# A change to a kernel

A Trainium2 kernel in raw Bass. Each change is traced through the code before it is run; then its result is given, and at the end why.

## The inputs

From the reference program:

~~~python
kernel_name = 'mk_gps_d1_gnn_r8_d618f6'
~~~

The reference program's inputs, by name, type and shape:

~~~text
x: float32 [6250, 256]
src: int32 [200000]
dst: int32 [200000]
edge_weight: float32 [200000]
L0_gnn_W_self: float32 [256, 256]
L0_gnn_W_neighbor: float32 [256, 256]
L0_gnn_bias: float32 [256]
L0_mix_w_qkv: float32 [1536, 256]
L0_mix_w_out: float32 [256, 512]
L0_mix_b_out: float32 [256]
L0_ffn_Wg: float32 [8, 256]
L0_ffn_bg: float32 [8]
L0_ffn_W1: float32 [8, 1024, 256]
L0_ffn_b1: float32 [8, 1024]
L0_ffn_W2: float32 [8, 256, 1024]
L0_ffn_b2: float32 [8, 256]
~~~

## The kernel

This version passes the check below. Parts that the changes do not touch are left out, as marked.

~~~python
import numpy as np
import concourse.bass as bass
from concourse import mybir
# ... lines 4 to 9 stand in the diff
P = 128
NODES = 6250
TILES = -(-NODES // P)
ROWS = TILES * P
D = 256
KD = D // P
EDGES = 200000
GT = 8
RING = 4
# ... lines 19 to 38 stand in the diff
INNER = HEADS * DH
PAIRS = INNER // P
E, H = 8, 1024
HJ = H // P
TOPK = 2
SLOT_TILES = 2 * -(-((ROWS * TOPK + E * (P - 1)) // P) // 2)
# ... lines 45 to 50 left out
INV = 7
# ... lines 52 to 62 left out
        self.tensor, self.at = tensor, 0
    def take(self, *shape, dtype=F32):
        n = int(np.prod(shape))
        view = self.tensor[:, self.at:self.at + n]
        self.at += n
        if dtype != F32:
            view = view.bitcast(dtype)
        if len(shape) == 2:
            view = view.rearrange("p (a b) -> p a b", a=shape[0])
        elif len(shape) == 3:
            view = view.rearrange("p (a b c) -> p a b c", a=shape[0], b=shape[1])
        return view
# ... lines 75 to 77 left out
def over_tiles(eng, body, ring=2):
# ... lines 79 to 84 left out
def over_tiles_lagged(eng, head, both, tail, ring=2):
# ... lines 86 to 99 left out
class Steps:
    def __init__(self, eng, s):
        self.eng, self.s, self.n = eng, s, 0
    def __call__(self, ins):
        ins.then_inc(self.s, 1)
        self.n += 1
        self.eng.wait_ge(self.s, self.n)
def graph_layer(nc, x, src, dst, dst_fwd, dst_rev, ew, w_self, w_nb, gnn_bias, w_q, w_kv, w_o, b_out, w_g, b_g, w_1, b_1, w_2, b_2, out):
    ctx = ExitStack()
    with ctx:
        def sb(name, shape, dt=F32):
            return ctx.enter_context(nc.sbuf_tensor(name, shape, dt))
        def ps(name, cols):
            return ctx.enter_context(nc.psum_tensor(name, [P, cols], F32))
        def sem(name):
            return ctx.enter_context(nc.semaphore(name))
        support_d = nc.dram_tensor("support_d", (ROWS, D), F32).ap()
        xnT_d = nc.dram_tensor("xnT_d", (TILES, P, D), F32).ap()
        xn2_d = nc.dram_tensor("xn2_d", (ROWS, D), F32).ap()
        rows = lambda t: t.rearrange("(t p) d -> p t d", p=P)
        ident = sb("ident", [P, P])
# ... lines 121 to 127 stand in the diff
        xn = sb("xn", [P, DEEP, D])
        xT = sb("xT", [P, 2, KD, P])
        sup = sb("sup", [P, 2, D])
        bias = sb("bias", [P, D])
        bias2 = sb("bias2", [P, D])
        st = sb("st", [P, TILES, 6])
        lnv = sb("lnv", [P, 6, TILES])
        mean, var, rstd, tmpa, tmpb, std = (lnv[:, i, :] for i in range(6))
        gtab = sb("gtab", [1, 2 * (GROUPS + 1)], I32)
# ... lines 137 to 143 stand in the diff
        gidx = sb("gidx", [P, 2], I32)
        sidx = sb("sidx", [P, 2], I32)
        rown = sb("rown", [P, 1])
# ... lines 147 to 149 left out
        b1T = sb("b1T", [P, E * HJ])
        big = sb("big", [P, 2 * E * HJ * D])
        accs = sb("accs", [P, TILES * D])
# ... lines 153 to 160 stand in the diff
        S = early.take(GT, P)
        wkv = early.take(KD, 2 * INNER)
# ... lines 163 to 183 stand in the diff
        gmax = early.take(GROUPS)
        gcol = early.take(4)
        grow = early.take(8, GROUPS)
        rrow = early.take(3, ROUNDS)
        assert early.at <= at_A
        early.at = at_A
        dfwd = early.take(CHUNKJ * P, dtype=I32)
        drev = early.take(CHUNKJ * P, dtype=I32)
        early.at = at_A
# ... lines 193 to 205 left out
        early.at = KEPT
# ... lines 207 to 211 left out
        dots = early.take(PAIRS, P)
        assert early.at == big.shape[1], early.at
        R = R_[:, :].rearrange("p (r n) -> p r n", n=RCOLS)
        L = xn[:, :, :].rearrange("p a d -> p (a d)")[:, 0:2 * UNROLL * P].rearrange("p (u q) -> p u q", q=P)
        apart = [v.rearrange("p (u q) -> p u q", q=P)[:, 0:UNROLL, :] for v in (
            sup[:, :, :].rearrange("p a d -> p (a d)"), xT[:, :, :, :].rearrange("p a k q -> p (a k q)"))]
        GH = GROUPS // 2
        psA = [ps(f"psA{i}", 512) for i in range(2)]
        psBB = ctx.enter_context(nc.psum_tensor("psBB", [P, 2, 512], F32))
        psB = [psBB[:, i, :] for i in range(2)]
        psC = [ps(f"psC{i}", 512) for i in range(2)]
        psD = ps("psD", 512)
        psE = ps("psE", 512)
        passed = sem("passed")
        def wait_apart(eng, *waits):
            for w, v in waits:
                wait(eng, w, v)
            if any(not isinstance(v, int) for _, v in waits):
# ... lines 230 to 247 stand in the diff
            return v.rearrange("p k n -> p (k n)")
        def per_head(v):
# ... lines 250 to 259 left out
        x_in = [sem(f"x_in{c}") for c in range(7)]
        e_in, w_in, b_in, ed_in = sem("e_in"), sem("w_in"), sem("b_in"), sem("ed_in")
        k_done, k_more = sem("k_done"), sem("k_more")
# ... lines 263 to 269 left out
        with nc.Block() as block:
            @block.sync
            def _(sp):
# ... lines 273 to 280 left out
                def store(c):
# ... lines 282 to 285 left out
                    sp.dma_start(support_d[bass.ds(c.t * P, P), :], sup[:, c.s, :]).then_inc(sup_out[c.s], 16)
# ... lines 287 to 291 left out
            def _(pool):
                nc.gpsimd.memset(ident[:, :], 0.0).then_inc(k_done, 1)
                nc.gpsimd.memset(before[:, :], 1.0).then_inc(k_done, 1)
                nc.gpsimd.memset(ones[:, :], 1.0).then_inc(k_done, 1)
                nc.gpsimd.memset(epsc[:, :], EPS).then_inc(k_done, 1)
                nc.gpsimd.iota(iota_i[:, :], pattern=[[1, P]], base=0, channel_multiplier=0).then_inc(k_done, 1)
                pool.wait_ge(k_done, 5)
                nc.gpsimd.affine_select(out=ident[:, :], in_=ident[:, :], compare_op=ALU.not_equal, fill=1.0,
                                        base=0, pattern=[[-1, P]], channel_multiplier=1).then_inc(k_done, 1)
# ... lines 301 to 331 stand in the diff
                    wait_apart(act,
                               (xn_read, c.t + 3),
                               (xT_out[c.s], c.uses * 16),
                               (sup_mm, c.t + 1))
                    nc.scalar.activation(flat(xT[:, c.s, :, :]), psA[c.s][:, 0:D], ACT.Copy).then_inc(xT_ready, 1)
# ... lines 337 to 345 left out
                over_tiles_lagged(act, evacuate, both, take_support)
# ... lines 347 to 360 stand in the diff
                dve.wait_ge(rng_T, 1)
                r = psB[0][0:GH, :].rearrange("g (q p) -> g q p", q=4)
                step(nc.vector.tensor_reduce(gcol[0:GH, 0:2], r[:, 0:2, :], AX.X, ALU.min))
# ... lines 364 to 370 stand in the diff
                rmax, rscan, rall = (rrow[0:1, i, :] for i in range(3))
                step(nc.vector.tensor_reduce(rmax, hi.rearrange("p (r s) -> p r s", s=RING), AX.X, ALU.max))
# ... lines 373 to 404 left out
                def norm(c):
                    dve.wait_ge(xn_read, c.t + 1)
                    nc.vector.tensor_scalar(xn[:, c.s, :], acc[:, c.t, :], mean[:, bass.ds(c.t, 1)],
                                            rstd[:, bass.ds(c.t, 1)], ALU.subtract, ALU.mult).then_inc(xn_ready, 1)
                    nc.vector.tensor_tensor(acc[:, c.t, :], acc[:, c.t, :], bias[:, :], ALU.add).then_inc(v1c, 1)
# ... lines 410 to 416 stand in the diff
                for q, v in enumerate((gmin, gmin, gmax, gmax)):
                    half = v[:, (q % 2) * GH:(q % 2 + 1) * GH]
                    last = nc.tensor.transpose(psB[0][0:GH, q * P:(q + 1) * P], half, ident[:, :])
# ... lines 420 to 443 left out
                over_tiles_lagged(pe, turn, both, support)
# ... lines 445 to 467 stand in the diff
                sp.dma_start(wkv, w_kv.rearrange("(k p) d -> p k d", p=P)).then_inc(kw_in, 16)
                def load_x(kt):
# ... lines 470 to 481 stand in the diff
            @block.gpsimd
            def _(pool):
                r0 = pool.value_load(r0tab[0:1, 0:1], min_val=0, max_val=ROUNDS - LIGHT_LEAST)
                HALF = RING * GT // 2
# ... lines 486 to 503 stand in the diff
                                   (group_used, i * RING + s + 1))
                        for t in range(GT):
                            nc.gpsimd.indirect_dma_start(
# ... lines 507 to 541 stand in the diff
                               (kv_mm, kt + 2),
                               (v2k, kt * 2 + 1))
                    for c in range(2):
                        nc.scalar.activation(sq[:, c * INNER:(c + 1) * INNER], psA[c][:, :], ACT.Square).then_inc(kv_sq, 1)
                def root(kt):
                    wait_apart(act, (v2k, kt * 2 + 2))
# ... lines 548 to 580 stand in the diff
                step(nc.vector.tensor_reduce(low(cmin), by_chunk(drev), AX.X, ALU.min))
# ... lines 582 to 596 stand in the diff
                    row = crow[0:1, i, 0:CHUNKP]
# ... lines 598 to 612 left out
                f, c, turns, scan, tmp = (wrow[0:1, i, :] for i in range(5))
# ... lines 614 to 642 left out
                dve.sem_inc(v2k, 1)
                dve.sem_inc(kv_w, 1)
                dve.wait_ge(dots_mm, 1)
                r0 = dve.value_load(r0tab[0:1, 0:1], min_val=0, max_val=ROUNDS - LIGHT_LEAST)
                block_before = dve.alloc_register("block_before")
                dve.reg_mov(block_before, 0)
                def add_sum(n1):
                    b = within(dve.snap(block_before), 0, TILES - 1)
# ... lines 651 to 691 stand in the diff
                               (dots_mm, kt + 1))
                    for c in range(2):
                        nc.vector.tensor_tensor(
                            per_head(kvn[:, c * INNER:(c + 1) * INNER]), per_head(psA[c][:, :]),
# ... lines 696 to 731 stand in the diff
                                            ident[0:CHUNKP, 0:CHUNKP], start=True, stop=True)
# ... lines 733 to 738 left out
                pe.wait_ge(counts, 1)
                for out_, v in ((psD, below), (psE, above)):
                    for j in range(CHUNKJ):
                        last = nc.tensor.matmul(out_[0:1, 0:WINDOWS], ones[0:CHUNKP, 0:1], v[0:CHUNKP, j, :],
# ... lines 743 to 778 stand in the diff
                               (kvn_ready, kt * 2 + 1))
                    for c in range(2):
                        for k in range(KD):
                            last = nc.tensor.matmul(psA[c][:, :], xk[:, k, :], wkv[:, k, c * INNER:(c + 1) * INNER],
# ... lines 783 to 825 stand in the diff
        xl_in = [sem(f"xl_in{s}") for s in range(2)]
        x1_mm, x1_add = sem("x1_mm"), sem("x1_add")
        stats3, std3, x1_out = sem("stats3"), sem("std3"), sem("x1_out")
        xn3_ready, xn3_read, xT3_ready, gate_mm = (sem(n) for n in ("xn3_ready", "xn3_read", "xT3_ready", "gate_mm"))
        gap, gap_exp, chosen, counted = (sem(n) for n in ("gap", "gap_exp", "chosen", "counted"))
        xn2_out = [sem(f"xn2_out{s}") for s in range(DEEP)]
        ew_in, b2_in, tok_ready, dummy_ready = sem("ew_in"), sem("b2_in"), sem("tok_ready"), sem("dummy_ready")
        places, inv_ready, inv_ph, inv_mm = (sem(n) for n in ("places", "inv_ready", "inv_ph", "inv_mm"))
        inv_L_ready = sem("inv_L_ready")
        route = Arena(accs)
        TE = (TILES, E)
        lg, eq, cand, one1, one2, lg2, both_, ta, tb, exc, slot = (route.take(*TE) for _ in range(11))
        m1, m2, i1, gapv, gexp, den = (route.take(TILES) for _ in range(6))
        te, tc, td, base = (route.take(E) for _ in range(4))
# ... lines 840 to 847 left out
        inv.at = max(inv.at, route.at)
        prob, tok1 = inv.take(TOPK, TILES), inv.take(TOPK, TILES)
        hi, lo = inv.take(TOPK, TILES), inv.take(TOPK, TILES)
# ... lines 851 to 1276 left out
    def padded(v, n, value=0):
# ... lines 1278 to 1308 left out
~~~

## The check

Each version is built for the chip and then run in the instruction-level simulator with its race detector on. The run must end, and the outputs must be finite and agree with the reference within bounds. A version can fail by a data race, a semaphore race, a deadlock, NaN or inf, wrong values, a read of memory that it has not written, or a refusal by the build. The simulator fills memory that was never written with NaN and refuses most reads of bytes that still belong to an earlier tile.

## Change 1, to the kernel above

~~~diff
--- before.py
+++ after.py
@@ -4,6 +4,7 @@
 from contextlib import ExitStack
 F32 = mybir.dt.float32
 I32 = mybir.dt.int32
+I16 = mybir.dt.int16
 ALU = mybir.AluOpType
 ACT = mybir.ActivationFunctionType
 AX = mybir.AxisListType
@@ -19,20 +20,25 @@
 GROUPS = RING * -(-EDGES // (P * GT * RING))
 ECOLS = GROUPS * GT
 ROUNDS = GROUPS // RING
-HEAVY = 6
+HEAVY = 5
 WIDE = 4
 WINDOWS = HEAVY * P // WIDE
 PER_BLOCK = P // WIDE
-STEPS = 4
-PER_STEP = PER_BLOCK // STEPS
+PER_TURN = 4
+TURNS = PER_BLOCK // PER_TURN
+GROUPS_TURN = 3
+GROUPS_BLOCK = GROUPS_TURN * TURNS + 2
+KV_BLOCK = TURNS + 1
+KV_TAIL = TILES - HEAVY * KV_BLOCK
 RCOLS = TILES * WIDE
 UNROLL = 3
 CHUNKP = 98
 CHUNKJ = ECOLS // CHUNKP
 assert CHUNKP * CHUNKJ == ECOLS
-LIGHT_LEAST = HEAVY * (STEPS + 1) + 1
+LIGHT_LEAST = -(-(HEAVY * GROUPS_BLOCK + KV_TAIL + 1) // RING)
 STREAM = 7
-assert TILES % STREAM == 0 and TILES == HEAVY * 2 * STEPS + 1
+MASK = 2 ** 20 - 1
+assert TILES % STREAM == 0 and KV_TAIL > 0
 NKEY = TILES * P
 assert ROUNDS % 2 == 1
 HEADS, DH = 8, 64
@@ -121,7 +127,6 @@
         iota = sb("iota", [P, P])
         ones = sb("ones", [P, P])
         before = sb("before", [P, P])
-        blockno = sb("blockno", [P, TILES])
         iota8 = sb("iota8", [P, E])
         iota_i = sb("iota_i", [P, P], I32)
         epsc = sb("epsc", [P, 1])
@@ -137,7 +142,8 @@
         r0tab = sb("r0tab", [1, 1], I32)
         wtab = sb("wtab", [1, 2 * (WINDOWS + 2)], I32)
         zeros = sb("zeros", [P, 1])
-        R_ = sb("R_", [P, 2 * 2 * UNROLL * RCOLS])
+        R_ = sb("R_", [P, 2 * UNROLL * RCOLS])
+        sup_s_ = sb("sup_s_", [P, 3 * D])
         slot_tok = sb("slot_tok", [P, SLOT_TILES + AHEAD], I32)
         slot_out = sb("slot_out", [P, SLOT_TILES], I32)
         slot_p = sb("slot_p", [P, SLOT_TILES])
@@ -153,8 +159,7 @@
         acc = accs[:, :].rearrange("p (t d) -> p t d", d=D)
         early = Arena(big)
         srcs = early.take(ECOLS + 2 * GT, dtype=I32)
-        dloc = early.take(ECOLS)
-        dblk = early.take(ECOLS)
+        dstf = early.take(ECOLS)
         wts = early.take(ECOLS + UNROLL)
         key = early.take(ECOLS + UNROLL)
         nlo = early.take(ECOLS + UNROLL)
@@ -163,21 +168,19 @@
         sq = early.take(2 * INNER)
         kvn = early.take(2 * INNER)
         idxs = early.take(RING * GT, dtype=I32)
-        wm = early.take(GT)
         kvs = early.take(3, 2 * HEADS)
         xk = early.take(KD, P)
         wmean = early.take(KD, 2 * HEADS)
-        wshift = early.take(WINDOWS)
-        iw = early.take(2, RCOLS)
-        iw_base = early.take(RCOLS)
         wfirst = early.take(WINDOWS + 1)
-        sup_s = early.take(STREAM, D)
+        nodes = early.take(TILES * P // 2).bitcast(I16)
+        sup_more = early.take(STREAM - 3, D)
+        sup_s = [sup_s_[:, s * D:(s + 1) * D] for s in range(3)] + [sup_more[:, s, :] for s in range(STREAM - 3)]
         at_G = early.at
         G = early.take(RING, GT, D)
         at_A = early.at
         A = early.take(TILES, P)
         assert early.at <= big.shape[1] - PAIRS * P, early.at
-        dsti = key[:, 0:ECOLS].bitcast(I32)
+        dsti = nlo[:, 0:ECOLS].bitcast(I32)
         early.at = at_G
         wn = early.take(KD, D)
         gmin = early.take(GROUPS)
@@ -230,18 +233,24 @@
                 eng.sem_inc(passed, 1)
         def within(v, low, high):
             return nc.s_assert_within(v, low, high, skip_runtime_bounds_check_because="it follows from the tables")
-        def loaded(eng, words):
+        def loaded(eng, words, *bounds):
             _, values = nc.values_load_multi_w_load_instructions(
-                words, [eng.engine], min_val=0, max_val=2 ** 23)
+                words, [eng.engine], min_val=0, max_val=MASK,
+                skip_runtime_bounds_check_because="the tables hold counts")
             return values
-        def pairs_of(eng, g):
-            first, block0, end = loaded(eng, gtab[0:1, bass.ds(g * 2, 3)])
-            return within(first, 0, GROUPS * TILES), within(block0, 0, TILES - 1), within(end, 1, GROUPS * TILES)
+        def count(eng, v, low, high):
+            return within(eng.snap(v & MASK), low, high)
+        def groups_of(eng, g, n):
+            words = loaded(eng, gtab[0:1, bass.ds(g * 2, 2 * n + 1)])
+            first = [count(eng, v, 0, GROUPS * TILES) for v in words[0::2]]
+            blocks = [within(v, 0, TILES - 1) for v in words[1::2]]
+            return [(first[j], blocks[j], within(first[j + 1], 1, GROUPS * TILES)) for j in range(n)]
         def windows_of(eng, W):
-            pb0, f0, pb1, f1, end0, _, end1 = loaded(eng, wtab[0:1, bass.ds(W * 2, 7)])
+            words = loaded(eng, wtab[0:1, bass.ds(W * 2, 2 * PER_TURN + 3)])
             turns = WINDOWS * ECOLS
-            return [(s, within(a, 0, turns), within(f, 0, ECOLS), within(e, 1, turns))
-                    for s, (a, f, e) in enumerate(((pb0, f0, end0), (pb1, f1, end1)))]
+            begin = [count(eng, v, 0, turns) for v in words[0::2]]
+            return [(j, begin[j], within(words[2 * j + 1], 0, ECOLS), within(begin[j + 2], 1, turns))
+                    for j in range(PER_TURN)]
         def chunk(eng, kk, pb, f, t):
             return within(eng.snap((kk - pb) * UNROLL + f + t), 0, ECOLS + UNROLL - 1)
         def flat(v):
@@ -301,31 +310,27 @@
                 nc.gpsimd.affine_select(out=before[:, :], in_=before[:, :], compare_op=ALU.is_ge, fill=0.0,
                                         base=-1, pattern=[[1, P]], channel_multiplier=-1).then_inc(k_done, 1)
                 nc.gpsimd.tensor_copy(iota[:, :], iota_i[:, :]).then_inc(k_done, 1)
-                nc.gpsimd.tensor_copy(blockno[:, :], iota_i[:, 0:TILES]).then_inc(k_done, 1)
+                pool.wait_ge(k_done, 8)
+                nc.gpsimd.tensor_scalar(iota8[:, :], iota[:, 0:E], -float(E), None, ALU.add).then_inc(k_done, 1)
                 pool.wait_ge(k_done, 9)
-                nc.gpsimd.tensor_scalar(iota8[:, :], iota[:, 0:E], -float(E), None, ALU.add).then_inc(k_done, 1)
-                pool.wait_ge(k_done, 10)
                 nc.gpsimd.iota(wfirst.bitcast(I32), pattern=[[WIDE, WINDOWS + 1]], base=0, channel_multiplier=0).then_inc(k_more, 1)
-                nc.gpsimd.iota(wshift.bitcast(I32), pattern=[[NKEY, HEAVY], [WIDE, PER_BLOCK]], base=0,
-                               channel_multiplier=0).then_inc(k_more, 1)
-                nc.gpsimd.iota(iw_base.bitcast(I32), pattern=[[P, TILES], [1, WIDE]], base=0, channel_multiplier=0).then_inc(k_more, 1)
+                nc.gpsimd.iota(nodes, pattern=[[1, TILES * P]], base=0, channel_multiplier=0).then_inc(k_more, 1)
                 nc.gpsimd.memset(zeros[:, :], 0.0).then_inc(k_more, 1)
                 nc.gpsimd.memset(srcs[:, ECOLS:], 0).then_inc(k_more, 1)
                 nc.gpsimd.memset(wts[:, ECOLS:], 0.0).then_inc(k_more, 1)
                 nc.gpsimd.memset(nlo[:, ECOLS:], 0.0).then_inc(k_more, 1)
+                pool.wait_ge(k_more, 6)
+                nc.gpsimd.tensor_copy(wfirst, wfirst.bitcast(I32)).then_inc(k_more, 1)
                 pool.wait_ge(k_more, 7)
-                for v in (wfirst, wshift, iw_base):
-                    nc.gpsimd.tensor_copy(v, v.bitcast(I32)).then_inc(k_more, 1)
-                pool.wait_ge(k_more, 10)
                 nc.gpsimd.iota(grow[0:1, 7, :].bitcast(I32), pattern=[[1, GROUPS]], base=0, channel_multiplier=0).then_inc(k_more, 1)
-                pool.wait_ge(k_more, 11)
+                pool.wait_ge(k_more, 8)
                 nc.gpsimd.tensor_copy(grow[0:1, 7, :], grow[0:1, 7, :].bitcast(I32)).then_inc(k_more, 1)
             @block.scalar
             def _(act):
                 act.dma_start(bias[:, :], gnn_bias.partition_broadcast(P)).then_inc(b_in, 16)
                 act.dma_start(bias2[:, :], b_out.partition_broadcast(P)).then_inc(b_in, 16)
                 act.sem_inc(xT_ready, 2)
-                act.wait_ge(k_done, 10)
+                act.wait_ge(k_done, 9)
                 act.wait_ge(stats1, 1)
                 nc.scalar.activation(std, var, ACT.Sqrt, bias=epsc[:, :], scale=1.0).then_inc(std1, 1)
                 def evacuate(c):
@@ -347,14 +352,13 @@
             @block.vector
             def _(dve):
                 step = Steps(dve, v1)
-                dve.wait_ge(k_done, 10)
+                dve.wait_ge(k_done, 9)
                 dve.wait_ge(e_in, 16)
-                blk_i, loc_i = dblk.bitcast(I32), dloc.bitcast(I32)
+                blk_i = key[:, 0:ECOLS].bitcast(I32)
                 step(nc.vector.tensor_scalar(blk_i, dsti, 7, None, ALU.arith_shift_right))
-                step(nc.vector.tensor_scalar(loc_i, dsti, P - 1, None, ALU.bitwise_and))
-                step(nc.vector.tensor_copy(dblk, blk_i))
-                step(nc.vector.tensor_copy(dloc, loc_i))
-                by_group = dblk.rearrange("p (g t) -> p g t", t=GT)
+                step(nc.vector.tensor_copy(key[:, 0:ECOLS], blk_i))
+                step(nc.vector.tensor_copy(dstf, dsti))
+                by_group = key[:, 0:ECOLS].rearrange("p (g t) -> p g t", t=GT)
                 step(nc.vector.tensor_reduce(gmin, by_group, AX.X, ALU.min))
                 step(nc.vector.tensor_reduce(gmax, by_group, AX.X, ALU.max))
                 dve.sem_inc(rng_cols, 1)
@@ -364,7 +368,7 @@
                 step(nc.vector.tensor_reduce(gcol[0:GH, 2:4], r[:, 2:4, :], AX.X, ALU.max))
                 dve.sem_inc(rng_red, 1)
                 dve.wait_ge(rng_row, 1)
-                dve.wait_ge(k_more, 12)
+                dve.wait_ge(k_more, 9)
                 lo, hi, cnt, total, zero, big_ = (grow[0:1, i, :] for i in range(6))
                 step(nc.vector.tensor_copy(lo, psB[1][0:1, 0:GROUPS]))
                 step(nc.vector.tensor_copy(hi, psB[1][0:1, GROUPS:2 * GROUPS]))
@@ -410,7 +414,7 @@
                 over_tiles(dve, norm)
             @block.tensor
             def _(pe):
-                pe.wait_ge(k_done, 10)
+                pe.wait_ge(k_done, 9)
                 pe.sem_inc(xn_read, 2)
                 pe.sem_inc(sup_mm, 2)
                 pe.wait_ge(rng_cols, 1)
@@ -445,23 +449,23 @@
         kw_in, xk_in = sem("kw_in"), sem("xk_in")
         idx_ready = sem("idx_ready")
         gathered = [sem(f"gathered{s}") for s in range(RING)]
-        group_used = sem("group_used")
-        v2, v2k, wm_ready, s_ready, s_used, ps_free = (sem(n) for n in (
-            "v2", "v2k", "wm_ready", "s_ready", "s_used", "ps_free"))
+        landed, group_used = sem("landed"), sem("group_used")
+        v2, v2k, s_ready, s_used, ps_free = (sem(n) for n in (
+            "v2", "v2k", "s_ready", "s_used", "ps_free"))
         kv_w, kv_mm, kv_sq, kv_std, kvn_ready, dots_mm = (sem(n) for n in (
             "kv_w", "kv_mm", "kv_sq", "kv_std", "kvn_ready", "dots_mm"))
         reach, reach_row, reach_excl, reach_col, counts, counts_row, tables = (sem(n) for n in (
             "reach", "reach_row", "reach_excl", "reach_col", "counts", "counts_row", "tables"))
-        iw_ready, abs_ready, l_ready, r_ready, lr_used = ([sem(f"{n}{s}") for s in range(2)] for n in (
-            "iw_ready", "abs_ready", "l_ready", "r_ready", "lr_used"))
+        abs_ready, l_ready, r_ready, lr_used = ([sem(f"{n}{s}") for s in range(2)] for n in (
+            "abs_ready", "l_ready", "r_ready", "lr_used"))
         evicted, applied, apply_added = (sem(n) for n in ("evicted", "applied", "apply_added"))
-        gathered_w = [sem(f"gathered_w{s}") for s in range(2)]
+        summed = [sem(f"summed{s}") for s in range(2)]
         sup_in = [sem(f"sup_in{s}") for s in range(STREAM)]
         sup_used = sem("sup_used")
         part = [p[:, 0:RCOLS] for p in (psD, psE)]
         mark = [p[:, RCOLS:RCOLS + 1] for p in (psD, psE)]
         whole = psC[1][:, 0:D]
-        parts_of = [range(0, 13), range(13, 25), range(25, 37), range(37, TILES)]
+        halves = [range(0, 25), range(25, TILES)]
         with nc.Block() as block:
             @block.sync
             def _(sp):
@@ -470,12 +474,15 @@
                     sp.wait_ge(kv_mm, kt + 1)
                     sp.dma_start(flat(xk), xnT_d[bass.ds(kt, 1), :, :].rearrange("a p d -> (a p) d")).then_inc(xk_in, 16)
                 with sp.Fori(0, HEAVY) as b:
-                    with sp.Fori(0, 2 * STEPS) as j:
-                        load_x(b * (2 * STEPS) + j)
-                    for hi in range(TILES):
-                        sp.wait_ge(sup_used, b * TILES + hi + 1)
-                        sp.dma_start(sup_s[:, hi % STREAM, :], support_d[hi * P:(hi + 1) * P, :]).then_inc(sup_in[hi % STREAM], 16)
-                load_x(TILES - 1)
+                    with sp.Fori(0, KV_BLOCK) as j:
+                        load_x(b * KV_BLOCK + j)
+                    with sp.Fori(0, TILES // STREAM) as h:
+                        for s in range(STREAM):
+                            sp.wait_ge(sup_used, b * TILES + h * STREAM + s + 1)
+                            sp.dma_start(sup_s[s],
+                                         support_d[bass.ds(h * (STREAM * P) + s * P, P), :]).then_inc(sup_in[s], 16)
+                with sp.Fori(HEAVY * KV_BLOCK, TILES) as kt:
+                    load_x(kt)
                 sp.wait_ge(xk_in, 16 * TILES)
                 for s in range(STREAM):
                     sp.wait_ge(sup_in[s], 16 * HEAVY * (TILES // STREAM))
@@ -486,18 +493,14 @@
                 def take_sources(r, h):
                     nc.gpsimd.tensor_copy(idxs[:, h * HALF:(h + 1) * HALF],
                                           srcs[:, bass.ds(r * (RING * GT) + h * HALF, HALF)]).then_inc(idx_ready, 1)
+                def tell_landed(s, value):
+                    pool.wait_ge(gathered[s], value)
+                    pool.sem_inc(landed, 1)
                 def gather_round(i, later):
                     for s in range(RING):
                         if s == 1:
-                            if later:
-                                wait_apart(pool,
-                                           (gathered[2], i * (16 * GT)),
-                                           (gathered[3], i * (16 * GT)))
                             take_sources(within(pool.snap(r0 + i), 0, ROUNDS - 1), 1)
                         if s == 3:
-                            wait_apart(pool,
-                                       (gathered[0], i * (16 * GT) + 16 * GT),
-                                       (gathered[1], i * (16 * GT) + 16 * GT))
                             take_sources(within(pool.snap(r0 + i + 1), 0, ROUNDS), 0)
                         wait_apart(pool,
                                    (idx_ready, i * 2 + s // 2 + 1),
@@ -507,35 +510,39 @@
                                 out=G[:, s, t, :], out_offset=None, in_=support_d,
                                 in_offset=bass.IndirectOffsetOnAxis(ap=idxs[:, s * GT + t:s * GT + t + 1], axis=0),
                             ).then_inc(gathered[s], 16)
+                            if t == GT // 2 and s > 0:
+                                tell_landed(s - 1, i * (16 * GT) + 16 * GT)
+                            elif t == GT // 2 and later:
+                                tell_landed(RING - 1, i * (16 * GT))
                 take_sources(r0, 0)
                 gather_round(0, False)
-                with pool.Fori(1, within(pool.snap(ROUNDS - r0), LIGHT_LEAST, ROUNDS)) as i:
+                rounds = within(pool.snap(pool.snap(ROUNDS - r0) & MASK), LIGHT_LEAST, ROUNDS)
+                with pool.Fori(1, rounds) as i:
                     gather_round(i, True)
+                tell_landed(RING - 1, rounds * (16 * GT))
             @block.scalar
             def _(act):
                 act.wait_ge(tables, 1)
-                def select_source(W, s, pb, f, end):
-                    wait_apart(act, (r_ready[s], pb * UNROLL + 1))
-                    nc.scalar.activation(iw[:, s, :], iw_base, ACT.Identity, bias=wshift[:, bass.ds(W + s, 1)],
-                                         scale=1.0).then_inc(iw_ready[s], 1)
+                def select_source(j, pb, f, end):
+                    s = j % 2
                     with act.Fori(pb, end) as kk:
                         for t in range(UNROLL):
                             c = chunk(act, kk, pb, f, t)
-                            wait_apart(act, (l_ready[s], kk * UNROLL + t + 1))
+                            act.wait_ge(l_ready[s], kk * UNROLL + t + 1)
                             nc.scalar.activation(apart[s][:, t, :], iota[:, :], ACT.Abs, bias=nlo[:, bass.ds(c, 1)],
                                                  scale=1.0).then_inc(abs_ready[s], 1)
                         for t in range(UNROLL):
                             wait_apart(act,
                                        (abs_ready[s], kk * UNROLL + t + 1),
-                                       (lr_used[s], kk * UNROLL + t + 1 + UNROLL))
+                                       (lr_used[s], kk * UNROLL + t + 1))
                             nc.scalar.activation(L[:, s * UNROLL + t, :], apart[s][:, t, :], ACT.Relu, bias=ones[:, 0:1],
                                                  scale=-1.0).then_inc(l_ready[s], 1)
-                def evict(b, W, j, s):
+                def evict(b, j, W, place):
                     wait_apart(act,
-                               (gathered_w[s], W // 2 + 1),
+                               (summed[j % 2], (W + j) // 2 + 1),
                                (applied, b + 1))
-                    at = within(act.snap(j * WIDE + s * WIDE), 0, P - WIDE)
-                    nc.scalar.activation(A[:, :, bass.ds(at, WIDE)], part[s].rearrange("p (h d) -> p h d", d=WIDE),
+                    at = within(act.snap(place * (PER_TURN * WIDE) + j * WIDE), 0, P - WIDE)
+                    nc.scalar.activation(A[:, :, bass.ds(at, WIDE)], part[j % 2].rearrange("p (h d) -> p h d", d=WIDE),
                                          ACT.Copy).then_inc(evicted, 1)
                 def square(kt):
                     wait_apart(act,
@@ -548,33 +555,30 @@
                     nc.scalar.activation(kvs[:, 1, :], kvs[:, 0, :], ACT.Sqrt, bias=epsc[:, :],
                                          scale=1.0 / DH).then_inc(kv_std, 1)
                 with act.Fori(0, HEAVY) as b:
-                    with act.Fori(0, STEPS) as j:
-                        for q in range(PER_STEP // 2):
-                            at = j * PER_STEP + 2 * q
-                            W = b * PER_BLOCK + at
-                            kt = b * (2 * STEPS) + j * 2 + q // 2
-                            two = windows_of(act, W)
-                            select_source(W, *two[0])
-                            if q % 2:
-                                root(kt)
-                            select_source(W, *two[1])
-                            if q % 2 == 0:
-                                square(kt)
-                            for s in range(2):
-                                evict(b, W, at, s)
-                square(TILES - 1)
-                root(TILES - 1)
+                    with act.Fori(0, TURNS) as j:
+                        W = b * PER_BLOCK + j * PER_TURN
+                        kt = b * KV_BLOCK + j
+                        four = windows_of(act, W)
+                        for pair in range(PER_TURN // 2):
+                            select_source(*four[2 * pair])
+                            select_source(*four[2 * pair + 1])
+                            (square, root)[pair](kt)
+                            evict(b, 2 * pair, W, j)
+                            evict(b, 2 * pair + 1, W, j)
+                    square(b * KV_BLOCK + TURNS)
+                    root(b * KV_BLOCK + TURNS)
+                with act.Fori(HEAVY * KV_BLOCK, TILES) as kt:
+                    square(kt)
+                    root(kt)
             @block.vector
             def _(dve):
                 step = Steps(dve, v2)
-                dve.sem_inc(group_used, RING - 1)
                 dve.sem_inc(s_used, GT)
                 for free in (s_ready, ps_free, kvn_ready, apply_added):
                     dve.sem_inc(free, 1)
                 for s in range(2):
-                    dve.sem_inc(r_ready[s], 1)
                     dve.sem_inc(l_ready[s], UNROLL)
-                    dve.sem_inc(lr_used[s], 2 * UNROLL)
+                    dve.sem_inc(lr_used[s], UNROLL)
                 by_chunk = lambda v: v[0:CHUNKP, :].rearrange("p (j e) -> p j e", e=P)
                 low = lambda v: v[0:CHUNKP, :]
                 step(nc.vector.tensor_reduce(low(cmax), by_chunk(dfwd), AX.X, ALU.max))
@@ -582,15 +586,15 @@
                 step(nc.vector.tensor_tensor_scan(low(pmax), low(cmax), low(cmax), -1.0, ALU.max, ALU.max))
                 step(nc.vector.tensor_tensor_scan(low(pmin), low(cmin), low(cmin), float(NODES), ALU.min, ALU.min))
                 dve.sem_inc(reach, 1)
-                lo_i, hi_i = nlo[:, 0:ECOLS].bitcast(I32), key[:, 0:ECOLS]
-                step(nc.vector.tensor_scalar(lo_i, srcs[:, 0:ECOLS], P - 1, None, ALU.bitwise_and))
-                step(nc.vector.tensor_copy(hi_i, srcs[:, 0:ECOLS]))
-                step(nc.vector.tensor_copy(nlo[:, 0:ECOLS], lo_i))
-                step(nc.vector.tensor_tensor(key[:, 0:ECOLS], key[:, 0:ECOLS], nlo[:, 0:ECOLS], ALU.subtract))
-                step(nc.vector.tensor_scalar(nlo[:, 0:ECOLS], nlo[:, 0:ECOLS], -1.0, None, ALU.mult))
-                step(nc.vector.tensor_tensor(key[:, 0:ECOLS], key[:, 0:ECOLS], dloc, ALU.add))
-                step(nc.vector.scalar_tensor_tensor(out=key[:, 0:ECOLS], in0=dblk, scalar=float(NKEY), in1=key[:, 0:ECOLS],
+                all_keys, all_lo, all_src = key[:, 0:ECOLS], nlo[:, 0:ECOLS], srcs[:, 0:ECOLS]
+                step(nc.vector.tensor_scalar(all_lo.bitcast(I32), all_src, P - 1, None, ALU.bitwise_and))
+                step(nc.vector.tensor_copy(all_lo, all_lo.bitcast(I32)))
+                step(nc.vector.scalar_tensor_tensor(out=all_keys, in0=all_keys, scalar=float((TILES - 1) * P), in1=dstf,
                                                     op0=ALU.mult, op1=ALU.add))
+                step(nc.vector.scalar_tensor_tensor(out=all_keys, in0=all_src, scalar=1.0, in1=all_keys,
+                                                    op0=ALU.mult, op1=ALU.add))
+                step(nc.vector.tensor_tensor(all_keys, all_keys, all_lo, ALU.subtract))
+                step(nc.vector.tensor_scalar(all_lo, all_lo, -1.0, None, ALU.mult))
                 step(nc.vector.memset(key[:, ECOLS:], -1.0))
                 dve.wait_ge(reach_row, 1)
                 for i, (op, start) in enumerate(((ALU.max, -1.0), (ALU.min, float(NODES)))):
@@ -651,41 +655,36 @@
                     dve.wait_ge(ps_free, n1)
                     nc.vector.tensor_tensor(acc[:, b, :], acc[:, b, :], psBB[:, within(dve.snap(n1 & 1), 0, 1), 0:D],
                                             ALU.add).then_inc(ps_free, 1)
-                def group(i, s):
-                    g = within(dve.snap((r0 + i) * RING + s), 0, GROUPS - 1)
-                    first, block0, end = pairs_of(dve, g)
-                    cols = bass.ds(g * GT, GT)
+                def groups_from(i, n):
+                    g = within(dve.snap(r0 * RING + i), 0, GROUPS - n)
+                    return [(within(dve.snap(g + j), 0, GROUPS - 1), *rest) for j, rest in enumerate(groups_of(dve, g, n))]
+                def select_node(g, first, block0, end):
                     with dve.Fori(first, end) as n:
                         b = within(dve.snap(n - first + block0), 0, TILES - 1)
                         dve.wait_ge(s_ready, n * GT + 1)
-                        nc.vector.scalar_tensor_tensor(
-                            out=wm, in0=dblk[:, cols], scalar=blockno[:, bass.ds(b, 1)],
-                            in1=wts[:, cols], op0=ALU.is_equal, op1=ALU.mult).then_inc(wm_ready, 1)
-                        dve.wait_ge(wm_ready, n + 1)
                         for t in range(GT):
+                            c = bass.ds(g * GT + t, 1)
                             dve.wait_ge(s_used, n * GT + t + 1)
-                            nc.vector.tensor_scalar(
-                                S[:, t, :], iota[:, :], dloc[:, bass.ds(g * GT + t, 1)], wm[:, t:t + 1],
-                                ALU.is_equal, ALU.mult).then_inc(s_ready, 1)
+                            nc.vector.tensor_scalar(S[:, t, :], nodes[:, bass.ds(b * P, P)], dstf[:, c], wts[:, c],
+                                                    ALU.is_equal, ALU.mult).then_inc(s_ready, 1)
                         add_sum(n + 1)
                         dve.reg_mov(block_before, b)
-                    dve.sem_inc(group_used, 1)
-                def select_place(W, s, pb, f, end):
-                    wait_apart(dve, (iw_ready[s], W // 2 + 1))
+                def select_place(place, j, pb, f, end):
+                    s = j % 2
+                    at = within(dve.snap(place * (PER_TURN * WIDE) + j * WIDE), 0, P - WIDE)
+                    places = nodes.rearrange("p (h d) -> p h d", d=P)[:, :, bass.ds(at, WIDE)]
                     with dve.Fori(pb, end) as kk:
-                        half = within(dve.snap(kk & 1), 0, 1)
                         for t in range(UNROLL):
-                            c = chunk(dve, kk, pb, f, t)
-                            wait_apart(dve, (lr_used[s], kk * UNROLL + t + 1))
-                            nc.vector.tensor_scalar(
-                                R[:, bass.ds(half * UNROLL + s * 2 * UNROLL + t, 1), :].rearrange("p a n -> p (a n)"),
-                                iw[:, s, :], key[:, bass.ds(c, 1)], wts[:, bass.ds(c, 1)],
-                                ALU.is_equal, ALU.mult).then_inc(r_ready[s], 1)
+                            c = bass.ds(chunk(dve, kk, pb, f, t), 1)
+                            dve.wait_ge(lr_used[s], kk * UNROLL + t + 1)
+                            nc.vector.tensor_scalar(R[:, s * UNROLL + t, :].rearrange("p (h d) -> p h d", d=WIDE),
+                                                    places, key[:, c], wts[:, c],
+                                                    ALU.is_equal, ALU.mult).then_inc(r_ready[s], 1)
                 def head_sums(kt):
-                    wait_apart(dve, (kv_sq, kt * 2 + 2))
+                    dve.wait_ge(kv_sq, kt * 2 + 2)
                     nc.vector.tensor_reduce(kvs[:, 0, :], per_head(sq), AX.X, ALU.add).then_inc(v2k, 1)
                 def normalise(kt):
-                    wait_apart(dve, (kv_std, kt + 1))
+                    dve.wait_ge(kv_std, kt + 1)
                     nc.vector.reciprocal(kvs[:, 2, :], kvs[:, 1, :]).then_inc(v2k, 1)
                     wait_apart(dve,
                                (v2k, kt * 2 + 3),
@@ -696,36 +695,49 @@
                             kvs[:, 2, c * HEADS:(c + 1) * HEADS].unsqueeze(2).to_broadcast([P, HEADS, DH]),
                             ALU.mult).then_inc(kvn_ready, 1)
                 with dve.Fori(0, HEAVY) as b:
-                    with dve.Fori(0, STEPS) as j:
-                        for q in range(PER_STEP // 2):
-                            W = b * PER_BLOCK + j * PER_STEP + 2 * q
-                            kt = b * (2 * STEPS) + j * 2 + q // 2
-                            for two in windows_of(dve, W):
-                                select_place(W, *two)
-                            if q % 2:
-                                normalise(kt)
-                            group(b * (STEPS + 1) + j, q)
-                            if q % 2 == 0:
-                                head_sums(kt)
-                    for s in range(RING):
-                        group(b * (STEPS + 1) + STEPS, s)
+                    with dve.Fori(0, TURNS) as j:
+                        kt = b * KV_BLOCK + j
+                        four = windows_of(dve, b * PER_BLOCK + j * PER_TURN)
+                        three = groups_from(b * GROUPS_BLOCK + j * GROUPS_TURN, GROUPS_TURN)
+                        select_place(j, *four[0])
+                        select_place(j, *four[1])
+                        head_sums(kt)
+                        select_node(*three[0])
+                        select_place(j, *four[2])
+                        select_place(j, *four[3])
+                        select_node(*three[1])
+                        normalise(kt)
+                        select_node(*three[2])
+                    two = groups_from(b * GROUPS_BLOCK + TURNS * GROUPS_TURN, 2)
+                    head_sums(b * KV_BLOCK + TURNS)
+                    select_node(*two[0])
+                    normalise(b * KV_BLOCK + TURNS)
+                    nc.vector.tensor_scalar(all_keys, all_keys, -float(NKEY), None, ALU.add).then_inc(v2, 1)
+                    select_node(*two[1])
                     dve.wait_ge(applied, b + 2)
                     nc.vector.tensor_tensor(acc[:, b, :], acc[:, b, :], whole, ALU.add).then_inc(apply_added, 1)
-                head_sums(TILES - 1)
-                normalise(TILES - 1)
-                with dve.Fori(LIGHT_LEAST - 1, within(dve.snap(ROUNDS - r0), LIGHT_LEAST, ROUNDS)) as i:
-                    for s in range(RING):
-                        group(i, s)
+                    dve.wait_ge(v2, b + (step.n + 1))
+                with dve.Fori(HEAVY * KV_BLOCK, TILES) as kt:
+                    one = groups_from(kt + HEAVY * (GROUPS_BLOCK - KV_BLOCK), 1)
+                    head_sums(kt)
+                    select_node(*one[0])
+                    normalise(kt)
+                with dve.Fori(HEAVY * GROUPS_BLOCK + KV_TAIL, within(dve.snap((ROUNDS - r0) * RING), LIGHT_LEAST * RING, GROUPS)) as i:
+                    one = groups_from(i, 1)
+                    select_node(*one[0])
                 pairs = dve.value_load(gtab[0:1, 2 * GROUPS:2 * GROUPS + 1], min_val=1, max_val=GROUPS * TILES)
                 dve.wait_ge(s_used, pairs * GT + GT)
                 add_sum(pairs + 1)
                 dve.wait_ge(dots_mm, TILES + 1)
-                step(nc.vector.tensor_copy(flat(dots), psC[0][:, :]))
+                nc.vector.tensor_copy(flat(dots), psC[0][:, :]).then_inc(v2, 1)
+                dve.wait_ge(v2, step.n + HEAVY + 1)
             @block.tensor
             def _(pe):
                 pe.sem_inc(kv_mm, 1)
                 pe.sem_inc(applied, 1)
                 pe.sem_inc(sup_used, STREAM)
+                pe.sem_inc(evicted, 2)
+                pe.sem_inc(group_used, RING)
                 pe.wait_ge(reach, 1)
                 for i, v in enumerate((pmax, pmin)):
                     last = nc.tensor.matmul(psE[0:1, i * CHUNKP:(i + 1) * CHUNKP], v[0:CHUNKP, CHUNKJ - 1:CHUNKJ],
@@ -743,36 +755,39 @@
                                                 start=(j == 0), stop=(j == CHUNKJ - 1))
                 last.then_inc(counts_row, 1)
                 pe.wait_ge(kv_w, 1)
-                pe.sem_inc(evicted, 2)
                 blank = S[:, 0:PAIRS, :].rearrange("p t q -> p (t q)")
                 nought = zeros[:, 0:1]
                 nc.tensor.matmul(psC[0][:, :], ident[:, :], blank, start=True, stop=False).then_inc(dots_mm, 1)
                 r0 = pe.value_load(r0tab[0:1, 0:1], min_val=0, max_val=ROUNDS - LIGHT_LEAST)
-                def group(i, s):
-                    g = within(pe.snap((r0 + i) * RING + s), 0, GROUPS - 1)
-                    first, block0, end = pairs_of(pe, g)
-                    wait_apart(pe, (gathered[s], i * (16 * GT) + 16 * GT))
+                def groups_from(i, n):
+                    g = within(pe.snap(r0 * RING + i), 0, GROUPS - n)
+                    return [(pe.snap(i + j), *rest) for j, rest in enumerate(groups_of(pe, g, n))]
+                def sum_group(i, first, block0, end):
+                    wait_apart(pe, (landed, i + 1))
+                    slot = within(pe.snap(i & (RING - 1)), 0, RING - 1)
                     with pe.Fori(first, end) as n:
                         pe.wait_ge(ps_free, n + 1)
                         bank = within(pe.snap(n & 1), 0, 1)
                         for t in range(GT):
                             pe.wait_ge(s_ready, n * GT + t + 2)
-                            nc.tensor.matmul(psBB[:, bank, 0:D], S[:, t, :], G[:, s, t, :],
+                            nc.tensor.matmul(psBB[:, bank, 0:D], S[:, t, :],
+                                             G[:, bass.ds(slot, 1), t, :].rearrange("p a d -> p (a d)"),
                                              start=(t == 0), stop=(t == GT - 1)).then_inc(s_used, 1)
-                def gather_window(W, s, pb, f, end):
-                    wait_apart(pe, (evicted, W + s + 1))
+                    used_mark = psBB[:, within(pe.snap(end & 1), 0, 1), D:D + 1]
+                    pe.wait_ge(ps_free, end + 1)
+                    nc.tensor.matmul(used_mark, ident[:, :], nought, start=True, stop=True).then_inc(group_used, 1)
+                def sum_window(W, j, pb, f, end):
+                    s = j % 2
+                    pe.wait_ge(evicted, W + j + 1)
                     nc.tensor.matmul(mark[s], ident[:, :], nought, start=True, stop=False)
                     with pe.Fori(pb, end) as kk:
-                        half = within(pe.snap(kk & 1), 0, 1)
                         for t in range(UNROLL):
                             wait_apart(pe,
                                        (l_ready[s], kk * UNROLL + t + 1 + UNROLL),
-                                       (r_ready[s], kk * UNROLL + t + 2))
-                            nc.tensor.matmul(
-                                part[s], L[:, s * UNROLL + t, :],
-                                R[:, bass.ds(half * UNROLL + s * 2 * UNROLL + t, 1), :].rearrange("p a n -> p (a n)"),
-                                start=False, stop=False).then_inc(lr_used[s], 1)
-                    nc.tensor.matmul(mark[s], ident[:, :], nought, start=False, stop=True).then_inc(gathered_w[s], 1)
+                                       (r_ready[s], kk * UNROLL + t + 1))
+                            nc.tensor.matmul(part[s], L[:, s * UNROLL + t, :], R[:, s * UNROLL + t, :],
+                                             start=False, stop=False).then_inc(lr_used[s], 1)
+                    nc.tensor.matmul(mark[s], ident[:, :], nought, start=False, stop=True).then_inc(summed[s], 1)
                 def keys_values(kt):
                     wait_apart(pe,
                                (xk_in, kt * 16 + 16),
@@ -783,43 +798,57 @@
                                                     start=(k == 0), stop=(k == KD - 1))
                     last.then_inc(kv_mm, 1)
                 def add_dots(kt, stop=False):
-                    wait_apart(pe, (kvn_ready, kt * 2 + 3))
+                    pe.wait_ge(kvn_ready, kt * 2 + 3)
                     for h in range(PAIRS):
                         cols = slice(h * P, (h + 1) * P)
                         last = nc.tensor.matmul(psC[0][:, cols], kvn[:, INNER + h * P:INNER + (h + 1) * P],
                                                 kvn[:, cols], start=False, stop=stop and h == PAIRS - 1)
                     last.then_inc(dots_mm, 1)
                 def apply(b, hi):
-                    wait_apart(pe, (sup_in[hi % STREAM], b * (16 * (TILES // STREAM)) + 16 * (hi // STREAM) + 16))
-                    nc.tensor.matmul(whole, A[:, hi, :], sup_s[:, hi % STREAM, :],
+                    pe.wait_ge(sup_in[hi % STREAM], b * (16 * (TILES // STREAM)) + 16 * (hi // STREAM) + 16)
+                    nc.tensor.matmul(whole, A[:, hi, :], sup_s[hi % STREAM],
                                      start=(hi == 0), stop=(hi == TILES - 1)).then_inc(sup_used, 1)
                 with pe.Fori(0, HEAVY) as b:
-                    with pe.Fori(0, STEPS) as j:
-                        for q in range(PER_STEP // 2):
-                            W = b * PER_BLOCK + j * PER_STEP + 2 * q
-                            kt = b * (2 * STEPS) + j * 2 + q // 2
-                            for two in windows_of(pe, W):
-                                gather_window(W, *two)
-                            if q % 2 == 0:
-                                keys_values(kt)
-                            group(b * (STEPS + 1) + j, q)
-                            if q % 2:
-                                add_dots(kt)
+                    with pe.Fori(0, TURNS) as j:
+                        W = b * PER_BLOCK + j * PER_TURN
+                        kt = b * KV_BLOCK + j
+                        four = windows_of(pe, W)
+                        three = groups_from(b * GROUPS_BLOCK + j * GROUPS_TURN, GROUPS_TURN)
+                        keys_values(kt)
+                        sum_window(W, *four[0])
+                        sum_window(W, *four[1])
+                        sum_group(*three[0])
+                        sum_window(W, *four[2])
+                        sum_window(W, *four[3])
+                        sum_group(*three[1])
+                        add_dots(kt)
+                        sum_group(*three[2])
+                    two = groups_from(b * GROUPS_BLOCK + TURNS * GROUPS_TURN, 2)
+                    keys_values(b * KV_BLOCK + TURNS)
                     wait_apart(pe,
                                (evicted, b * PER_BLOCK + PER_BLOCK + 2),
                                (apply_added, b + 1))
-                    for s in range(RING):
-                        for hi in parts_of[s]:
-                            apply(b, hi)
-                        if s == RING - 1:
-                            pe.wait_ge(sup_used, b * TILES + TILES + STREAM)
-                            pe.sem_inc(applied, 1)
-                        group(b * (STEPS + 1) + STEPS, s)
+                    for hi in halves[0]:
+                        apply(b, hi)
+                    sum_group(*two[0])
+                    for hi in halves[1]:
+                        apply(b, hi)
+                    pe.wait_ge(sup_used, b * TILES + TILES + STREAM)
+                    pe.sem_inc(applied, 1)
+                    add_dots(b * KV_BLOCK + TURNS)
+                    sum_group(*two[1])
+                with pe.Fori(HEAVY * KV_BLOCK, TILES - 1) as kt:
+                    one = groups_from(kt + HEAVY * (GROUPS_BLOCK - KV_BLOCK), 1)
+                    keys_values(kt)
+                    sum_group(*one[0])
+                    add_dots(kt)
+                one = groups_from(HEAVY * GROUPS_BLOCK + KV_TAIL - 1, 1)
                 keys_values(TILES - 1)
-                with pe.Fori(LIGHT_LEAST - 1, within(pe.snap(ROUNDS - r0), LIGHT_LEAST, ROUNDS)) as i:
-                    for s in range(RING):
-                        group(i, s)
+                sum_group(*one[0])
                 add_dots(TILES - 1, True)
+                with pe.Fori(HEAVY * GROUPS_BLOCK + KV_TAIL, within(pe.snap((ROUNDS - r0) * RING), LIGHT_LEAST * RING, GROUPS)) as i:
+                    one = groups_from(i, 1)
+                    sum_group(*one[0])
         m_in, masked, dwo_mm, dwo_ready, m_mm, m_ready = (sem(n) for n in (
             "m_in", "masked", "dwo_mm", "dwo_ready", "m_mm", "m_ready"))
         v3, v3b, v3c = sem("v3"), sem("v3b"), sem("v3c")
~~~

### Trace

1. The diff in order.
 - Constants: I16 added; HEAVY 5, PER_TURN 4, TURNS 8, GROUPS_BLOCK 26, KV_BLOCK 9, KV_TAIL 4, LIGHT_LEAST 34, MASK.
 - Buffers: `blockno`, `dloc`, `dblk`, `wm`, `wshift`, `iw` and `iw_base` go. `R_` is halved. `sup_s_`, `sup_more`, `dstf` and `nodes` (int16) arrive. `dsti` moves to `nlo`.
 - Table loaders are rewritten with wider reads.
 - The constants phase renumbers `k_done` and `k_more`.
 - Block 1 vector code keeps block numbers in `key`.
 - Semaphores: `landed` and `summed` arrive, `iw_ready` and `wm_ready` go.
 - Sync, pool, scalar, vector and tensor loops are restructured. `group_used` moves to the tensor engine, and keys are shifted by `-NKEY` per block.

2. Space. GROUPS = 196, ECOLS = 1568, ROUNDS = 49. In words: 1584 + 1568 + 3·1571 + 1024 + 2048 + 2048 + 32 + 48 + 256 + 32 + 161 + 3136 + 1024 = 17674 = at_G (the old sum was 17694). Adding G 8192 gives 25866, and A 6272 gives 32138. The limit is 32768 − 512 = 32256, so it fits. Outside `big`, `R_` loses 1176 words, `blockno` loses 49, and `sup_s_` adds 768. `nodes` is 3136 words, or 6272 int16, and the largest value is 6271.

3. Constant counts. `k_done`: five, two selects, the iota copy makes 8, `iota8` makes 9; every printed waiter asks 9. `k_more`: two iotas and four memsets make 6, the copy 7, the iota 8, the copy 9; vector waits 9. Both agree.

4. Table bounds. `wtab` has 324 words; the last W is 156, so 312 + 11 = 323. `gtab` has 394; g ≤ 193 reads to 386 + 7 = 393. `words[0::2]` of 11 gives six begins, and `begin[j + 2]` reaches index 5. Chunk counts run per parity, so W + 2 is the right end.

5. Do the keys still identify edges? key = blk·6144 + dst + src − lo = blk·6272 + loc + 128·hi. `nodes` seen at `h*128 + at + d` matches it when blk equals b after b subtractions. The next block gives at least 6272 and the previous at most −1. The padding stays −1 because `all_keys` stops at ECOLS. The largest value is far below 2^24. `dsti` in `nlo` is copied to `dstf` and shifted into `key` before block 2 overwrites `nlo`.

6. Is the in-place key shift ordered? Its reads are vector instructions in `select_place`. Before it, `head_sums(b*9+8)` waits on `kv_sq`, which the scalar engine raises after the last `evict`, and that waits on `summed`, after all `r_ready`. The write raises `v2`, and `dve.wait_ge(v2, b + (step.n + 1))` precedes the next block's reads. The final copy waits `step.n + HEAVY + 1` = n + 5 + 1. This matters because the Trainium skill (VectorE: DVE Perf Modes) says the drain does not make a same-engine read-after-write safe.

7. Pool's removed gather waits. Can `take_sources` overwrite indices in use? Half 1 at s = 1 of round i: `tell_landed(2)` ran in s = 3 of round i−1, and `tell_landed(3, i*128)` in s = 0 of round i. Half 0 at s = 3: slots 0 and 1 were told at s = 1 and s = 2. Each wait asks the full total of everything issued on that semaphore, so no partial DMA count passes. `landed` rises in group order, 0, 1, 2, 3, with the last told after the loop.

8. `group_used` starts at 4, and gather (i, s) waits 4i+s+1, which means group 4(i−1)+s is finished. The increment sits on a matmul after that group's readers; the Trainium skill (PSUM page) says matmuls start and complete in program order. Telling group k needs gather k+1 started, so groups up to k−3 used; the tensor engine waiting there has finished k−1. No cycle. Slot 3 may now be gathered at once; the overlay at at_G takes 2623 words, below slot 3 at 6144.

9. The new mark `psBB[:, end & 1, D:D+1]` with `start=True`. Bank end&1 held pair end−2. `ps_free >= end+1` means `add_sum(end)` has read it. A concurrent `add_sum(end+1)` reads the other bank. The next reader of this bank needs `s_used` from pair end, issued after the mark. For end = 0 the wait is 1, which the initial increment gives. The clear of written bits hurts nothing, since pair end also begins with start.

10. Single-buffered R. `lr_used` starts at 3; chunk q waits q+1, so chunk q−3 in the same slot is consumed. `r_ready` starts at 0 and tensor waits q+1. `l_ready` starts at 3 and tensor waits q+4. The scalar Relu waits q+1 on `lr_used`, consistent with the start.

11. Evictions. `evicted` starts at 2; window w waits w+1, so w−2 is evicted from the same bank. `summed[j % 2]` waits (W+j)//2+1: for W = 4, j = 3 this is 4, the fourth odd window. The column is place·16 + 4j on both writer and selector. Apply of block b waits 32b+34.

12. Turn order across engines. Tensor: kv, w0, w1, g0, w2, w3, g1, dots, g2. Vector: p0, p1, head, g0, p2, p3, g1, normalise, g2. Scalar: s0, s1, square, e0, e1, s2, s3, root, e2, e3. kv(kt) needs normalise(kt−1), earlier in vector order. dots(kt) needs normalise(kt), which needs root, which needs w2 and w3 progress, already passed. Block end: apply needs the evictions only; vector's g24 waits at most for the first apply half, and `whole` is read after `applied` b+2. No cycle appears.

13. Sync: per block nine `load_x`, then 49 support loads with `sup_used` starting at 7, so load n waits for use n−7. Tensor's ninth kv precedes apply, and the next block's x load follows the last support load. `sup_in` asks b·112 + 16·(hi//7) + 16, one transfer in flight per slot.

14. Tail. Groups: 5·26 = 130, kt + 85 gives 130 to 133, tensor's last is 133, and both loops begin at 134 and end at (49−r0)·4 ≥ 136. kt totals 49, and `dots_mm` reaches 50. One oddity: `pe.snap(i + j)` receives a plain 133 there; no printed line shows a refusal. The hidden lines for `r0tab` and the window counts use the constants by name, as far as shown.

15. Weighing: no printed count or lifetime fails. The riskiest new access is the mark into `psBB` beside vector's reads, closed by `pe.wait_ge(ps_free, end + 1)`. The remaining doubt is the build, through register use and the constant snap. The forecast is a pass.

Verdict before the run: it passes the check (chance of passing: 77 in 100).

### Result

The version passed the check. It also gave the right result on a Trainium2 chip.

## Why change 1 passed

A near version deadlocked:

~~~text
DeadlockException: Deadlock detected!
simulate(): machine quiescent with 6 timeline(s) still parked — deadlock:
  The program has branches, so an instruction said to be still to come may never run.
  Core 0: ACT is stuck at I-159 (EventSemaphore, just before kernel.py:335): k_done (Sem112) is 9 and must be >= 10. Everything found on this core that adds to it has run; PL I-139 (TensorScalarPtr, kernel.py:314) is the last in program order.
[cut]
~~~

From that version to this one:

~~~diff
--- before.py
+++ after.py
@@ -331,5 +331,5 @@
                 act.dma_start(bias2[:, :], b_out.partition_broadcast(P)).then_inc(b_in, 16)
                 act.sem_inc(xT_ready, 2)
-                act.wait_ge(k_done, 10)
+                act.wait_ge(k_done, 9)
                 act.wait_ge(stats1, 1)
                 nc.scalar.activation(std, var, ACT.Sqrt, bias=epsc[:, :], scale=1.0).then_inc(std1, 1)
@@ -465,6 +465,5 @@
         part = [p[:, 0:RCOLS] for p in (psD, psE)]
         mark = [p[:, RCOLS:RCOLS + 1] for p in (psD, psE)]
-        whole, used_mark = psC[1][:, 0:D], psA[1][:, 0:1]
-        used_mark = psD[:, 511:512]
+        whole = psC[1][:, 0:D]
         halves = [range(0, 25), range(25, TILES)]
         with nc.Block() as block:
@@ -518,5 +517,5 @@
                 take_sources(r0, 0)
                 gather_round(0, False)
-                rounds = within(pool.snap(ROUNDS - r0), LIGHT_LEAST, ROUNDS)
+                rounds = within(pool.snap(pool.snap(ROUNDS - r0) & MASK), LIGHT_LEAST, ROUNDS)
                 with pool.Fori(1, rounds) as i:
                     gather_round(i, True)
@@ -765,5 +764,5 @@
                     return [(pe.snap(i + j), *rest) for j, rest in enumerate(groups_of(pe, g, n))]
                 def sum_group(i, first, block0, end):
-                    pe.wait_ge(landed, i + 1)
+                    wait_apart(pe, (landed, i + 1))
                     slot = within(pe.snap(i & (RING - 1)), 0, RING - 1)
                     with pe.Fori(first, end) as n:
@@ -775,4 +774,6 @@
                                              G[:, bass.ds(slot, 1), t, :].rearrange("p a d -> p (a d)"),
                                              start=(t == 0), stop=(t == GT - 1)).then_inc(s_used, 1)
+                    used_mark = psBB[:, within(pe.snap(end & 1), 0, 1), D:D + 1]
+                    pe.wait_ge(ps_free, end + 1)
                     nc.tensor.matmul(used_mark, ident[:, :], nought, start=True, stop=True).then_inc(group_used, 1)
                 def sum_window(W, j, pb, f, end):
~~~

The change removes the `blockno` copy, which raised `k_done`. The remaining increments are five constants, two `affine_select` calls, the `iota` copy (8) and `iota8` (9). The total is therefore 9, and a wait for 10 can never be met. `act.wait_ge(k_done, 9)`, with the same value on the vector and tensor engines, keeps the version right.

The near version left `act.wait_ge(k_done, 10)` on the scalar engine. Its message says that ACT is stuck because `k_done` "is 9 and must be >= 10", and that PL I-139 is the last adder in program order. Six timelines park. That the others wait behind ACT is likely, since the message is cut; one printed link is that `std1` is raised only after this wait. In the starting kernel the same wait of 10 was met, because the `blockno` copy gave the ninth increment and `iota8` the tenth. The rule comes from the code's count and is confirmed by the message.

The riskiest new access is `used_mark` in `psBB`. `pe.wait_ge(ps_free, end + 1)` means that `add_sum(end)` has read bank `end & 1`, while `add_sum(end + 1)` reads the other bank. The PSUM page counts two engines on one bank and quadrant as a collision. The near version has no such wait, but its mark lies in `psD` and it deadlocked on `k_done`, so no printed run tests this wait.

The trace in hindsight. The forecast was right. Step 3 decided the point that the near run exposes; step 9 closed the new PSUM access.

Step 3 also says "every printed waiter asks 9". False: pool also waits for 5 and 8 on `k_done`; only the scalar, vector and tensor waits and pool's last one ask 9.

Step 12 says "apply needs the evictions only". False: it also waits `(apply_added, b + 1)` and `sup_in`. Both are met, by the initial increment or the previous block's add, and by the sync loads.

Step 9 tests "For end = 0", but `within(first[j + 1], 1, GROUPS * TILES)` puts `end` at 1 or more.

Step 14 rested partly on left-out table lines. The pass settles its doubt about `pe.snap(i + j)` with 133, and step 15's doubt about the build.

To carry over. When a change removes an instruction that raises a counted setup semaphore, recount the remaining increments and compare the total with the wait on every engine, since one stale wait stalls the kernel.
